# A change to a kernel

A Trainium2 kernel in Tile for eight cores. Each change is traced through the code before it is run; then its result is given, and at the end why.

## The inputs

From the reference program:

~~~python
kernel_name = 'mk_adaln_d1_jaxref_r2_a84835'
~~~

The reference program's inputs, by name, type and shape, before any split over the cores:

~~~text
L0_attn_x: bfloat16 [4, 2048, 512]
L0_attn_W_kv_down: bfloat16 [512, 128]
L0_attn_W_k_up: bfloat16 [128, 512]
L0_attn_W_v_up: bfloat16 [128, 512]
L0_attn_W_q: bfloat16 [512, 512]
L0_attn_W_q_rope: bfloat16 [512, 32]
L0_attn_W_k_rope: bfloat16 [128, 32]
L0_attn_W_o: bfloat16 [512, 512]
L0_ffn_W_r: bfloat16 [512, 512]
L0_ffn_W_k: bfloat16 [512, 512]
L0_ffn_W_v: bfloat16 [512, 512]
L0_ffn_mu_r: bfloat16 [512]
L0_ffn_mu_k: bfloat16 [512]
L0_c: bfloat16 [4, 512]
L0_wmod: bfloat16 [512, 3072]
~~~

## The kernel

This version passes the check below.

~~~python
import numpy as np
import concourse.bass as bass
from concourse import mybir
F32 = mybir.dt.float32
BF16 = mybir.dt.bfloat16
ACT = mybir.ActivationFunctionType
OP = mybir.AluOpType
T = 2048
D = 512
NH = 16
def input_shard_spec():
    return {
        "L0_attn_x": (("core_a", "core_b"), None, None),
        "L0_c": (("core_a", "core_b"), None),
    }
def _tables():
    inv = 1.0 / 10000.0 ** (np.arange(0, 32, 2, dtype=np.float32) / 32)
    fr = np.outer(np.arange(T, dtype=np.float32), inv.astype(np.float32)).astype(np.float32)
    cos, sin = np.cos(fr).T, np.sin(fr).T
    cs = np.concatenate([cos, cos, -sin, sin], axis=0).astype(np.float32)
    sel = np.zeros((2, 128, 2), np.float32)
    sel[0, :, 0] = 1.0
    sel[1, :, 1] = 1.0
    return np.ascontiguousarray(cs), sel
def kernel(tc, ins, outs):
    nc = tc.nc
    out = outs[0]
    x_d = ins["L0_attn_x"]
    cs_np, sel_np = _tables()
    cs_d = nc.inline_tensor(cs_np, name="rope_cs")
    sel_d = nc.inline_tensor(sel_np, name="half_sel")
    pid = nc.partition_id()
    half = pid % 2
    peer = pid + 1 - 2 * half
    offs = [512 * half, 512 * (3 - half), 512 * (1 - half), 1024 * (1 - half)]
    from contextlib import ExitStack
    with ExitStack() as st:
        E = st.enter_context
        cst = E(tc.tile_pool(name="cst", bufs=1))
        tmp = E(tc.tile_pool(name="tmp", bufs=2))
        ptp = E(tc.tile_pool(name="ptp", bufs=4))
        post = E(tc.tile_pool(name="post", bufs=1))
        ps_s = E(tc.tile_pool(name="ps_s", bufs=2, space=bass.MemoryType.PSUM))
        ps_a = E(tc.tile_pool(name="ps_a", bufs=1, space=bass.MemoryType.PSUM))
        ps_m = E(tc.tile_pool(name="ps_m", bufs=2, space=bass.MemoryType.PSUM))
        dr = E(tc.tile_pool(name="dr", bufs=1, space=bass.MemoryType.DRAM))
        cnt = [0]
        def mtile(shape, dt=F32):
            cnt[0] += 1
            return ps_m.tile(shape, dt, tag="m", name=f"m{cnt[0]}")
        x_own = cst.tile([128, 8, D], BF16, name="x_own")
        tabs = {}
        sel = cst.tile([128, 2], F32, name="sel")
        def xsrc(j):
            return x_d[0, bass.ds(offs[j], 512), :].rearrange("(t p) d -> p t d", p=128)
        nc.sync.dma_start(out=x_own[:, 0:4, :], in_=xsrc(0))
        cT = cst.tile([128, 4], BF16, name="cT")
        nc.scalar.dma_start(out=cT[:], in_=ins["L0_c"][:, :].rearrange("o (k p) -> p (o k)", p=128))
        wm_v = ins["L0_wmod"][:, :].rearrange("(k p) n -> p k n", p=128)
        def load_w(name, key, cols, eng):
            t = cst.tile([128, 4, cols], BF16, name=name)
            eng.dma_start(out=t[:], in_=ins[key][:, :].rearrange("(k p) n -> p k n", p=128))
            return t
        wms = {}
        def load_wm(n, eng):
            wms[n] = tmp.tile([128, 4, 512], BF16, tag="ld", name=f"wm{n}", bufs=4)
            eng.dma_start(out=wms[n][:], in_=wm_v[:, :, 512 * n:512 * (n + 1)])
        load_wm(0, nc.scalar)
        load_wm(1, nc.scalar)
        wkvd = load_w("wkvd", "L0_attn_W_kv_down", 128, nc.sync)
        wku = cst.tile([128, 512], BF16, name="wku")
        nc.sync.dma_start(out=wku[:], in_=ins["L0_attn_W_k_up"][:, :])
        wvu = cst.tile([128, 512], BF16, name="wvu")
        nc.sync.dma_start(out=wvu[:], in_=ins["L0_attn_W_v_up"][:, :])
        wkr = cst.tile([128, 64], BF16, name="wkr")
        nc.sync.dma_start(out=wkr[:, 0:32], in_=ins["L0_attn_W_k_rope"][:, :])
        wqr = cst.tile([128, 4, 64], BF16, name="wqr")
        nc.sync.dma_start(out=wqr[:, :, 0:32], in_=ins["L0_attn_W_q_rope"][:, :].rearrange("(k p) n -> p k n", p=128))
        wq = load_w("wq", "L0_attn_W_q", 512, nc.sync)
        nc.sync.dma_start(out=sel[:], in_=sel_d[bass.ds(half, 1), :, :].rearrange("o p n -> p (o n)"))
        def load_tab(j):
            tabs[j] = tmp.tile([64, 512], F32, tag="tab", name=f"tab{j}")
            nc.sync.dma_start(out=tabs[j][:], in_=cs_d[:, bass.ds(offs[j], 512)])
        load_tab(0)
        load_tab(1)
        nc.sync.dma_start(out=x_own[:, 4:8, :], in_=xsrc(1))
        xt = {0: x_own[:, 0:4, :], 1: x_own[:, 4:8, :]}
        wo = load_w("wo", "L0_attn_W_o", 512, nc.sync)
        muk = cst.tile([128, 4], BF16, name="muk")
        mur = cst.tile([128, 4], BF16, name="mur")
        nc.sync.dma_start(out=muk[:], in_=ins["L0_ffn_mu_k"][:].rearrange("(k p) -> p k", p=128))
        nc.sync.dma_start(out=mur[:], in_=ins["L0_ffn_mu_r"][:].rearrange("(k p) -> p k", p=128))
        ident = cst.tile([128, 128], BF16, name="ident")
        nc.gpsimd.memset(ident[:], 0.0)
        nc.gpsimd.affine_select(out=ident[:], in_=ident[:], compare_op=OP.not_equal, fill=1.0, base=0, pattern=[[-1, 128]], channel_multiplier=1)
        mhalf = cst.tile([128, 8], F32, name="mhalf")
        nc.gpsimd.memset(mhalf[:], -0.5)
        nc.vector.tensor_copy(wkr[:, 32:48], wkr[:, 16:32])
        nc.vector.tensor_copy(wkr[:, 48:64], wkr[:, 0:16])
        nc.vector.tensor_copy(wqr[:, :, 32:48], wqr[:, :, 16:32])
        nc.vector.tensor_copy(wqr[:, :, 48:64], wqr[:, :, 0:16])
        cth = cst.tile([128, 4], F32, name="cth")
        nc.scalar.activation(cth[:], cT[:], ACT.Tanh, scale=0.5)
        sT = cst.tile([128, 4], BF16, name="sT")
        ch = cst.tile([128, 4], F32, name="ch")
        nc.vector.tensor_scalar(ch[:], cT[:], 0.5, None, OP.mult)
        nc.vector.scalar_tensor_tensor(sT[:], cth[:], 1.0, ch[:], OP.add, OP.mult)
        sTb = cst.tile([128, 4, 128], BF16, name="sTb")
        nc.vector.tensor_copy(sTb[:], sT[:].unsqueeze(2).broadcast_to([128, 4, 128]))
        mods = cst.tile([128, 16], F32, name="mods")
        def colmods(n, dst0, plus):
            p = mtile([128, 4])
            for j in range(4):
                for k in range(4):
                    nc.tensor.matmul(p[:, j:j + 1], wms[n][:, k, 128 * j:128 * (j + 1)], sT[:, k:k + 1], start=(k == 0), stop=(k == 3))
            nc.vector.tensor_scalar(mods[:, dst0:dst0 + 4], p[:], plus, None, OP.add)
        wz = ptp.tile([128, 512], BF16, tag="pt", name="wz")
        nc.vector.memset(wz[:], 0.0)
        wp = mtile([128, 512])
        for _ in range(20):
            nc.tensor.matmul(wp[:], wz[:, 0:128], wz[:], start=True, stop=True)
        colmods(0, 0, 0.0)
        colmods(1, 4, 1.0)
        gab = cst.tile([128, D], BF16, name="gab")
        gbb = cst.tile([128, D], BF16, name="gbb")
        wop = wo
        def gate_row(n, dst, k2):
            p = mtile([128, D])
            for k in range(4):
                nc.tensor.matmul(p[:], sTb[:, k, :], wms[n][:, k, :], start=(k == 0), stop=(k == 3))
            sg = post.tile([128, D], BF16, tag="d", name=f"sg{n}", bufs=2)
            nc.vector.tensor_scalar(sg[:], p[:], 0.0, 2.0, OP.is_ge, OP.mult)
            nc.vector.tensor_scalar(sg[:], sg[:], -1.0, None, OP.add)
            ab = post.tile([128, D], F32, tag="u", name=f"ab{n}")
            nc.vector.tensor_tensor(ab[:], p[:], sg[:], OP.mult)
            yield
            nc.vector.tensor_scalar(ab[:], ab[:], 0.25, k2, OP.max, OP.mult)
            nc.vector.tensor_tensor(dst[:], ab[:], sg[:], OP.mult)
            yield
        wT = {}
        def ffn_weight(name, key):
            nat = tmp.tile([128, 4, D], BF16, tag="ld", name=f"nat_{name}", bufs=4)
            nc.sync.dma_start(out=nat[:], in_=ins[key][:, :].rearrange("(k p) n -> p k n", p=128))
            t = cst.tile([128, 4, D], BF16, name=f"wT_{name}")
            wT[name] = t
            def step(c):
                def f():
                    p = mtile([128, 4, 128], BF16)
                    for k in range(4):
                        nc.tensor.transpose(p[:, k, :], nat[:, k, 128 * c:128 * (c + 1)], ident[:])
                    if name == "v":
                        nc.vector.tensor_tensor(t[:, c, :], p[:].rearrange("p a b -> p (a b)"), gbb[:], OP.mult)
                    else:
                        nc.vector.tensor_copy(t[:, c, :], p[:].rearrange("p a b -> p (a b)"))
                return f
            return [step(c) for c in range(4)]
        kp = cst.tile([128, 8, T], BF16, name="kp")
        qp = cst.tile([128, 8, 1024], BF16, name="qp")
        qf = qp
        vp = cst.tile([128, 16, NH, 33], BF16, name="vp")
        nc.gpsimd.memset(vp[:, :, :, 32:33], 1.0)
        done = set()
        def need(*tags):
            while not all(t in done for t in tags):
                yield "W"
        def mark(tag):
            done.add(tag)
        ctx = [dict() for _ in range(4)]
        def evac(j, n, o, i):
            if j < 2 and n % 2 == 0:
                nc.scalar.copy(o, i)
            else:
                nc.vector.tensor_copy(o, i)
        def pro_h(j):
            x, cx = xt[j], ctx[j]
            mv = tmp.tile([128, 4, 2], F32, tag="mv", name=f"mv{j}")
            ve = tmp.tile([128, 4], F32, tag="ve", name=f"ve{j}")
            rs = tmp.tile([128, 4], F32, tag="rs", name=f"rs{j}")
            xn = tmp.tile([128, 4, D], BF16, tag="xn", name=f"xn{j}", bufs=1)
            for t in range(4):
                bs = tmp.tile([128, 6], F32, tag="bs", name=f"bs{j}_{t}")
                nc.vector.bn_stats(bs[:], x[:, t, :])
                nc.vector.bn_aggr(mv[:, t, :], bs[:])
                if t == 1 and j:
                    yield
            nc.vector.tensor_scalar(ve[:], mv[:, :, 1], 1e-5, None, OP.add)
            nc.gpsimd.tensor_tensor(rs[:], ve[:], mhalf[:, 0:4], OP.pow)
            yield
            for t in range(4):
                nc.vector.tensor_scalar(xn[:, t, :], x[:, t, :], mv[:, t, 0:1], rs[:, t:t + 1], OP.subtract, OP.mult)
            yield
            hT = tmp.tile([128, 4, 512], BF16, tag="hT", name=f"hT{j}")
            cx["hT"] = hT
            for c in range(4):
                p = mtile([128, 4, 128], BF16)
                for t in range(4):
                    nc.tensor.transpose(p[:, t, :], xn[:, t, 128 * c:128 * (c + 1)], ident[:])
                o = hT[:, c, :]
                i = p[:].rearrange("p a b -> p (a b)")
                if c % 2 == 0:
                    nc.scalar.activation(o, i, ACT.Identity, bias=mods[:, c:c + 1], scale=mods[:, 4 + c:5 + c])
                else:
                    nc.vector.tensor_scalar(o, i, mods[:, 4 + c:5 + c], mods[:, c:c + 1], OP.mult, OP.add)
                yield
            p = mtile([128, 512])
            for c in range(4):
                nc.tensor.matmul(p[:], wkvd[:, c, :], hT[:, c, :], start=(c == 0), stop=(c == 3))
            ck = tmp.tile([128, 512], BF16, tag="ck", name=f"ck{j}")
            nc.vector.tensor_copy(ck[:], p[:])
            cx["ck"] = ck
            mark(("ck", j))
            yield
            mark(("cks", j))
            incs[f"ck{j}"] = cc.remote_dma_broadcast_einops(gck[j], ck[:], remote_sem=cc.sems[10 + j], repeat="R p f -> S R p f")
        def pro_recv():
            for j in range(2):
                cc.wait_inc(cc.sems[10 + j], incs[f"ck{j}"], acquire=[gck[j]])
            for j, sl in ((3, 1 - half), (2, 0)):
                if j == 3:
                    load_tab(3)
                ck = tmp.tile([128, 512], BF16, tag="cko", name=f"ck{j}")
                src = gck_t[bass.ds(sl, 1), :, :, :] if j == 3 else gck_t[0:1, :, :, :]
                src = src.rearrange("a (b h) p f -> a b h p f", h=2)[:, bass.ds(pid // 2, 1), bass.ds(1 - half, 1)]
                nc.sync.dma_start(out=ck[:], in_=src.rearrange("a b h p f -> p (a b h f)"))
                ctx[j]["ck"] = ck
        def rope(which, j):
            cx, c0 = ctx[j], 512 * j
            p = mtile([128, 512])
            if which == "k":
                nc.tensor.matmul(p[0:64, :], wkr[:], cx["ck"][:], start=True, stop=True)
            else:
                for c in range(4):
                    nc.tensor.matmul(p[0:64, :], wqr[:, c, :], cx["hT"][:, c, :], start=(c == 0), stop=(c == 3))
            t1 = tmp.tile([32, 512], F32, tag="t1", name=f"t1{which}{j}", bufs=1)
            t2 = tmp.tile([32, 512], F32, tag="t2", name=f"t2{which}{j}", bufs=1)
            nc.vector.tensor_tensor(t1[:], p[0:32, :], tabs[j][0:32, :], OP.mult)
            nc.vector.tensor_tensor(t2[:], p[32:64, :], tabs[j][32:64, :], OP.mult)
            r = tmp.tile([32, 512], BF16, tag="rp", name=f"rp{which}{j}")
            nc.vector.tensor_tensor(r[:], t1[:], t2[:], OP.add)
            dst = kp if which == "k" else qp
            for a in (32, 96):
                nc.sync.dma_start(out=dst[a:a + 32, :, c0:c0 + 512], in_=r[:].unsqueeze(1).broadcast_to([32, 8, 512]))
        def up(which, j):
            cx, c0 = ctx[j], 512 * j
            u = tmp.tile([128, 4, 512], BF16, tag="up", name=f"up{which}{j}")
            for m in range(4):
                p = mtile([128, 512])
                if which == "k":
                    nc.tensor.matmul(p[:], wku[:, 128 * m:128 * (m + 1)], cx["ck"][:], start=True, stop=True)
                else:
                    for c in range(4):
                        nc.tensor.matmul(p[:], wq[:, c, 128 * m:128 * (m + 1)], cx["hT"][:, c, :], start=(c == 0), stop=(c == 3))
                evac(j, m, u[:, m, :], p[:])
                if m < 3:
                    yield
            dst = kp if which == "k" else qp
            for a in range(4):
                lo = 64 * (a % 2)
                nc.sync.dma_start(out=dst[lo:lo + 32, (a // 2)::2, c0:c0 + 512], in_=u[32 * a:32 * (a + 1), :, :])
            yield
        def pro_k(j):
            rope("k", j)
            yield
            yield from up("k", j)
        def pro_q(j):
            rope("q", j)
            yield
            yield from up("q", j)
        def pro_v(j):
            for t in range(4):
                p = mtile([128, 512])
                nc.tensor.matmul(p[:], ctx[j]["ck"][:, 128 * t:128 * (t + 1)], wvu[:], start=True, stop=True)
                evac(j, t, vp[:, 4 * j + t, :, 0:32], p[:].rearrange("p (h d) -> p h d", d=32))
                yield
        def s_qf(p):
            def f():
                t = tmp.tile([128, 512], BF16, tag="qft", name=f"qft{p}", bufs=1)
                nc.vector.tensor_scalar(t[:], qp[:, p, 512:1024], sel[:, 0:1], None, OP.mult)
                u = tmp.tile([128, 512], BF16, tag="qfu", name=f"qfu{p}", bufs=1)
                nc.vector.tensor_scalar(u[:], qp[:, p, 0:512], sel[:, 1:2], None, OP.mult)
                nc.vector.tensor_tensor(qf[:, p, 0:512], t[:], u[:], OP.add)
            return f
        olow = [cst.tile([128, NH, 33], F32, name=f"olow{i}") for i in range(4)]
        ohx = [cst.tile([128, NH, 33], F32, name=f"ohx{i}") for i in range(4)]
        def segment(kind, i, on_start=None, on_end=None):
            def setup():
                if on_start:
                    on_start()
                if kind == "L":
                    return qp[:, :, 128 * i:128 * (i + 1)]
                if kind == "F":
                    return qf[:, :, 128 * i:128 * (i + 1)]
                return qp[:, :, 512 + 128 * i:512 + 128 * (i + 1)]
            if kind == "L":
                kts, diag = [i] + list(range(i)), i
            elif kind == "F":
                kts, diag = [12, 13, 14, 15], -1
            else:
                kts, diag = [4 + i] + list(range(4, 4 + i)) + [0, 1, 2, 3, 8, 9, 10, 11], 4 + i
            blocks = [(p, kt) for p in range(8) for kt in kts]
            c = {"acc": None, "q": None}
            out_groups = []
            for g0 in range(0, len(blocks), 4):
                out_groups.append(group(kind, i, g0, blocks, diag, c, setup, on_end))
            return out_groups
        def group(kind, i, g0, blocks, diag, c, setup, on_end):
            grp = blocks[g0:g0 + 4]
            st = {}
            def score():
                if g0 == 0:
                    c["q"] = setup()
                q = c["q"]
                s = ps_s.tile([128, 2, 512], F32, tag="s", name=f"s{kind}{i}_{g0}")
                for b, (p, kt) in enumerate(grp):
                    for h in range(2):
                        nc.tensor.matmul(
                            s[:, h, 128 * b:128 * (b + 1)],
                            kp[64 * h:64 * (h + 1), p, 128 * kt:128 * (kt + 1)],
                            q[64 * h:64 * (h + 1), p, :],
                            start=True, stop=True,
                        )
                pt = ptp.tile([128, 2, 512], BF16, tag="pt", name=f"pt{kind}{i}_{g0}")
                nc.scalar.activation(pt[:], s[:], ACT.Exp, scale=0.125)
                for b, (p, kt) in enumerate(grp):
                    if kt == diag:
                        a = pt[:, :, 128 * b:128 * (b + 1)]
                        nc.gpsimd.affine_select(out=a, in_=a, compare_op=OP.is_ge, fill=0.0, base=0, pattern=[[0, 2], [1, 128]], channel_multiplier=-1)
                st["pt"] = pt
            def pv():
                pt = st["pt"]
                total = 4 * (len(blocks) // 8) * 2
                for b, (p, kt) in enumerate(grp):
                    n = g0 + b
                    part = p // 4
                    if n % (len(blocks) // 2) == 0:
                        c["acc"] = [ps_a.tile([128, 512], F32, tag=f"acc{r}", name=f"acc{kind}{i}_{part}_{r}") for r in range(2)]
                        c["n"] = 0
                    acc = c["acc"]
                    for h in range(2):
                        hd = 2 * p + h
                        for r in range(2):
                            nc.tensor.matmul(
                                acc[r][:, 33 * (hd - 8 * part):33 * (hd - 8 * part + 1)],
                                pt[64 * r:64 * (r + 1), h, 128 * b:128 * (b + 1)], vp[64 * r:64 * (r + 1), kt, hd, :],
                                start=(c["n"] == 0), stop=(c["n"] == total - 1), skip_group_check=True,
                            )
                        c["n"] += 1
                    if c["n"] == total:
                        finish_half(kind, i, part, acc)
                if g0 + 4 >= len(blocks) and on_end:
                    on_end()
            return score, pv
        def finish_half(kind, i, part, acc):
            a0, a1 = (acc[r][:, 0:264].rearrange("p (h d) -> p h d", d=33) for r in range(2))
            lo, hx = olow[i][:, 8 * part:8 * part + 8, :], ohx[i][:, 8 * part:8 * part + 8, :]
            if kind == "L":
                nc.vector.tensor_copy(lo, a0)
                nc.vector.tensor_tensor(lo, a1, lo, OP.add)
            elif kind == "F":
                nc.vector.tensor_copy(hx, a0)
                nc.vector.tensor_tensor(hx, a1, hx, OP.add)
                nc.vector.scalar_tensor_tensor(lo, hx, sel[:, 1:2], lo, OP.mult, OP.add)
            else:
                nc.vector.scalar_tensor_tensor(hx, hx, sel[:, 0:1], a0, OP.mult, OP.add)
                nc.vector.tensor_tensor(hx, a1, hx, OP.add)
        h2 = [cst.tile([128, 4, 513], BF16, name=f"h2_{s}") for s in range(2)]
        x2s = [x_own[:, r, :] for r in range(8)]
        def post_attn(hi, i, tail=False):
            o = ohx[i] if hi else olow[i]
            r = 4 * hi + i
            c = {}
            rc = post.tile([128, NH, 1], F32, tag="rc", name=f"rc{r}")
            nc.vector.reciprocal(rc[:], o[:, :, 32:33])
            an = post.tile([128, NH, 32], BF16, tag="an", bufs=2, name=f"an{r}")
            (nc.vector if tail else nc.gpsimd).tensor_tensor(an[:], o[:, :, 0:32], rc[:].broadcast_to([128, NH, 32]), OP.mult)
            yield
            p = mtile([128, 4, 128], BF16)
            anf = an[:].rearrange("p h d -> p (h d)")
            for k in range(4):
                nc.tensor.transpose(p[:, k, :], anf[:, 128 * k:128 * (k + 1)], ident[:])
            aT = post.tile([128, 4, 128], BF16, tag="aT", bufs=2, name=f"aT{r}")
            nc.vector.tensor_copy(aT[:], p[:])
            yield
            p = mtile([128, D])
            for k in range(4):
                nc.tensor.matmul(p[:], aT[:, k, :], wop[:, k, :], start=(k == 0), stop=(k == 3))
            x2 = x2s[r]
            nc.vector.tensor_tensor(x2, p[:], x2, OP.add)
            bs = post.tile([128, 6], F32, tag="bs2", bufs=2, name=f"bs2{r}")
            nc.vector.bn_stats(bs[:], x2)
            mv = post.tile([128, 2], F32, tag="mv2", bufs=3, name=f"mv2{r}")
            nc.vector.bn_aggr(mv[:], bs[:])
            ve = post.tile([128, 1], F32, tag="ve2", bufs=2, name=f"ve2{r}")
            nc.vector.tensor_scalar(ve[:], mv[:, 1:2], 1e-5, None, OP.add)
            rs = post.tile([128, 1], F32, tag="rs2", bufs=3, name=f"rs2{r}")
            nc.gpsimd.tensor_tensor(rs[:], ve[:], mhalf[:, 0:1], OP.pow)
            yield
            xn = post.tile([128, D], BF16, tag="xn2", bufs=2, name=f"xn2{r}")
            nc.vector.tensor_scalar(xn[:], x2, mv[:, 0:1], rs[:], OP.subtract, OP.mult)
            yield
            p = mtile([128, 4, 128], BF16)
            for k in range(4):
                nc.tensor.transpose(p[:, k, :], xn[:, 128 * k:128 * (k + 1)], ident[:])
            for k in range(4):
                nc.vector.tensor_scalar(h2[hi][:, k, 1 + 128 * i:1 + 128 * (i + 1)], p[:, k, :], mods[:, 12 + k:13 + k], mods[:, 8 + k:9 + k], OP.mult, OP.add)
            mark(("a", hi, i))
            yield
        gath = [dr.tile([8, 128, D], BF16, name=f"gath{r}") for r in range(8)]
        def post_ffn(hi, i):
            r = 4 * hi + i
            c = {}
            cur = h2[hi][:, :, 1 + 128 * i:1 + 128 * (i + 1)]
            prv = h2[hi][:, :, 128 * i:128 * (i + 1)]
            yield from need(("a", hi, i), ("a", hi, i - 1) if i else ("halo", hi))
            d = post.tile([128, 4, 128], BF16, tag="d", bufs=2, name=f"d{r}")
            nc.gpsimd.tensor_tensor(d[:], cur, prv, OP.subtract)
            yield
            for nm, mu in (("k", muf[:, 0:4]), ("r", muf[:, 4:8])):
                xk = post.tile([128, 4, 128], BF16, tag="x" + nm, bufs=2, name=f"x{nm}{r}")
                for k in range(4):
                    nc.vector.scalar_tensor_tensor(xk[:, k, :], d[:, k, :], mu[:, k:k + 1], prv[:, k, :], OP.mult, OP.add)
                c[nm] = xk
                yield
            p = mtile([128, 4, 128])
            for m in range(4):
                for k in range(4):
                    nc.tensor.matmul(p[:, m, :], wT["k"][:, k, 128 * m:128 * (m + 1)], c["k"][:, k, :], start=(k == 0), stop=(k == 3))
            yield
            rl = post.tile([128, 4, 128], BF16, tag="rl", name=f"rl{r}")
            nc.scalar.activation(rl[:], p[:], ACT.Relu)
            ka = post.tile([128, 4, 128], BF16, tag="ka", bufs=2, name=f"ka{r}")
            nc.vector.tensor_tensor(ka[:], rl[:], rl[:], OP.mult)
            yield
            p = mtile([128, D])
            for k in range(4):
                nc.tensor.matmul(p[:], c["r"][:, k, :], wT["r"][:, k, :], start=(k == 0), stop=(k == 3))
            yield
            th = post.tile([128, D], BF16, tag="th", bufs=2, name=f"th{r}")
            nc.scalar.activation(th[:], p[:], ACT.Tanh, scale=0.5)
            yield
            p = mtile([128, D])
            for k in range(4):
                nc.tensor.matmul(p[:], ka[:, k, :], wT["v"][:, k, :], start=(k == 0), stop=(k == 3))
            u = post.tile([128, D], F32, tag="u", name=f"u{r}")
            nc.vector.scalar_tensor_tensor(u[:], th[:], 1.0, p[:], OP.add, OP.mult)
            ob = post.tile([128, D], BF16, tag="ob", name=f"ob{r}", bufs=3)
            nc.vector.tensor_tensor(ob[:], u[:], x2s[r], OP.add)
            yield
            send(r, ob)
            mark(("s", r))
        gck_t = dr.tile([2, 8, 128, 512], BF16, name="gck")
        gck = [gck_t[0], gck_t[1]]
        halo_l = cst.tile([128, 8, 4], BF16, name="halo_l")
        halo_h = cst.tile([128, 8, 4], BF16, name="halo_h")
        cc = E(tc.collective(replica_groups=[list(range(8))], shared_outs=[g[:] for g in gath] + [halo_l[:], halo_h[:], gck_t[:]], sems=12))
        incs = {}
        def send(r, ob):
            incs[r] = cc.remote_dma_broadcast_einops(gath[r][:], ob[:], remote_sem=cc.sems[r], repeat="R p f -> S R p f")
        def store(hi, i):
            def f():
                r = 4 * hi + i
                cc.wait_inc(cc.sems[r], incs[r], acquire=[gath[r][:]])
                g = gath[r][:].rearrange("(b h) p f -> h b p f", h=2)
                for hf in range(2):
                    t0 = (512 * (3 - hf) if hi else 512 * hf) + 128 * i
                    nc.sync.dma_start(out=out[:, t0:t0 + 128, :], in_=g[hf])
            return f
        muf = cst.tile([128, 8], F32, name="muf")
        nc.vector.tensor_copy(muf[:, 0:4], muk[:])
        nc.vector.tensor_copy(muf[:, 4:8], mur[:])
        def run(*gens):
            for g in gens:
                for _ in g:
                    pass
        run(pro_h(0), pro_k(0), pro_q(0), pro_v(0))
        for n in (2, 3, 4, 5):
            load_wm(n, nc.sync)
        def g_mods():
            yield from gate_row(2, gab, 1.0)
            mark("mk")
            for k in range(4):
                nc.vector.tensor_tensor(wo[:, k, :], wo[:, k, :], gab[:], OP.mult)
                if k % 2:
                    yield
            colmods(3, 8, 0.0)
            mark("mr")
            yield
            colmods(4, 12, 1.0)
            yield
            yield from gate_row(5, gbb, 0.5)
            mark("mv")
        hsem = {}
        def halo(hi):
            yield from need(("a", hi, 3))
            hs = post.tile([128, 4], BF16, tag="hs", name=f"hs{hi}")
            nc.vector.tensor_copy(hs[:].unsqueeze(2), h2[hi][:, :, 512:513])
            yield
            hb = (halo_l, halo_h)[hi]
            n = cc.remote_dma_broadcast_einops(hb[:], hs[:], remote_sem=cc.sems[8 + hi], repeat="R p c -> S p R c")
            for _ in range(8):
                yield
            cc.wait_inc(cc.sems[8 + hi], n, acquire=[hb[:]])
            pr = post.tile([128, 4], BF16, tag="pr", name=f"pr{hi}")
            nc.sync.dma_start(out=pr[:], in_=hb[:].rearrange("p (b h) c -> p b h c", h=2)[:, bass.ds(pid // 2, 1), bass.ds(1 - half, 1), :].rearrange("p b h c -> p (b h c)"))
            for _ in range(5):
                yield
            col = h2[hi][:, :, 0:1]
            if hi == 0:
                nc.vector.tensor_scalar(col, pr[:].unsqueeze(2), sel[:, 1:2], None, OP.mult)
            else:
                t = post.tile([128, 4, 1], F32, tag="prt", name="prt")
                nc.vector.tensor_scalar(t[:], pr[:].unsqueeze(2), sel[:, 0:1], None, OP.mult)
                nc.vector.scalar_tensor_tensor(col, h2[0][:, :, 512:513], sel[:, 1:2], t[:], OP.mult, OP.add)
            mark(("halo", hi))
            yield
        def stores(hi, i):
            yield from need(("s", 4 * hi + i))
            for _ in range(10):
                yield
            store(hi, i)()
            yield
        active, waiting = [], []
        WIDTH = [4]
        def add(*gens):
            waiting.extend(gens)
        def seq(*parts):
            for p in parts:
                if callable(p):
                    p()
                    yield
                elif isinstance(p, int):
                    for _ in range(p):
                        yield
                else:
                    yield from p
        def stage():
            for _ in range(64):
                while len(active) < WIDTH[0] and waiting:
                    active.append(waiting.pop(0))
                if not active:
                    return False
                g = active.pop(0)
                try:
                    r = next(g)
                except StopIteration:
                    continue
                active.append(g)
                if r != "W":
                    return True
            return False
        def drain():
            while stage():
                pass
            assert not active and not waiting
        def steps(fs):
            for f in fs:
                f()
                yield
        def ffn_w(name, key):
            yield from need("m" + name)
            yield from steps(ffn_weight(name, key))
        def f_start():
            drain()
            for p in range(8):
                s_qf(p)()
            load_tab(2)
            add(up("k", 1), pro_v(1), pro_k(2), pro_v(2))
            add(g_mods())
            for nm, key in (("k", "L0_ffn_W_k"), ("r", "L0_ffn_W_r"), ("v", "L0_ffn_W_v")):
                add(ffn_w(nm, key))
        def low_done():
            add(post_attn(0, 3), post_attn(0, 0), halo(0), post_attn(0, 1), post_attn(0, 2))
            add(post_ffn(0, 1), post_ffn(0, 2), post_ffn(0, 0), post_ffn(0, 3))
            add(*[stores(0, i) for i in (1, 2, 0, 3)])
        def h3_done():
            add(post_attn(1, 3), halo(1))
        def h0_done():
            add(post_attn(1, 0), post_ffn(1, 0), stores(1, 0))
        def h1_done():
            add(post_attn(1, 1), post_ffn(1, 1), stores(1, 1))
        groups = []
        for i in (3, 0, 1, 2):
            groups += segment("L", i)
        for i in (3, 0, 1, 2):
            groups += segment("F", i, on_start=f_start if i == 3 else None, on_end=low_done if i == 2 else None)
        hend = {3: h3_done, 0: h0_done, 1: h1_done}
        for i in (3, 0, 1, 2):
            groups += segment("H", i, on_start=drain if i == 3 else None, on_end=hend.get(i))
        add(pro_h(1))
        add(seq(need(("ck", 1)), lambda: rope("k", 1), pro_q(1)))
        add(seq(need(("cks", 1)), 6, pro_recv, 2, pro_k(3), pro_v(3)))
        DEPTH = 2
        E(tc.manual_schedule(engines={mybir.EngineType.PE, mybir.EngineType.Activation, mybir.EngineType.DVE, mybir.EngineType.Pool, mybir.EngineType.SP}))
        credit = 0.0
        for n, (score, pv) in enumerate(groups):
            score()
            credit += 2 if n < 20 or n >= 52 else 1.5
            while credit >= 1:
                stage()
                credit -= 1
            if n >= DEPTH:
                groups[n - DEPTH][1]()
        for n in range(len(groups) - DEPTH, len(groups)):
            groups[n][1]()
        add(post_attn(1, 2, True))
        drain()
        add(post_ffn(1, 2), post_ffn(1, 3))
        drain()
        for i in range(2, 4):
            store(1, i)()
~~~

## The check

Each version is built for the chip and then run in the instruction-level simulator with its race detector on. The run must end, and the outputs must be finite and agree with the reference within bounds. A version can fail by a data race, a semaphore race, a deadlock, NaN or inf, wrong values, a read of memory that it has not written, or a refusal by the build. The simulator fills memory that was never written with NaN and refuses most reads of bytes that still belong to an earlier tile. Tile gives a tile its slot at its first write; tiles of one tag take their slots in the order in which the code first writes them, while other ready work may be reordered; a deadlock over slots is found when the kernel is built.

## Change 1, to the kernel above

~~~diff
--- before.py
+++ after.py
@@ -45,6 +45,13 @@
         ps_m = E(tc.tile_pool(name="ps_m", bufs=2, space=bass.MemoryType.PSUM))
         dr = E(tc.tile_pool(name="dr", bufs=1, space=bass.MemoryType.DRAM))
         cnt = [0]
+        pe_cols = [0]
+        def mm(o, l, r, **kw):
+            pe_cols[0] += r.shape[-1]
+            nc.tensor.matmul(o, l, r, **kw)
+        def tr(o, i):
+            pe_cols[0] += 128
+            nc.tensor.transpose(o, i, ident[:])
         def mtile(shape, dt=F32):
             cnt[0] += 1
             return ps_m.tile(shape, dt, tag="m", name=f"m{cnt[0]}")
@@ -53,7 +60,8 @@
         sel = cst.tile([128, 2], F32, name="sel")
         def xsrc(j):
             return x_d[0, bass.ds(offs[j], 512), :].rearrange("(t p) d -> p t d", p=128)
-        nc.sync.dma_start(out=x_own[:, 0:4, :], in_=xsrc(0))
+        for e, t in ((nc.sync, 0), (nc.scalar, 2)):
+            e.dma_start(out=x_own[:, t:t + 2, :], in_=x_d[0, bass.ds(offs[0] + 128 * t, 256), :].rearrange("(t p) d -> p t d", p=128))
         cT = cst.tile([128, 4], BF16, name="cT")
         nc.scalar.dma_start(out=cT[:], in_=ins["L0_c"][:, :].rearrange("o (k p) -> p (o k)", p=128))
         wm_v = ins["L0_wmod"][:, :].rearrange("(k p) n -> p k n", p=128)
@@ -112,12 +120,12 @@
             p = mtile([128, 4])
             for j in range(4):
                 for k in range(4):
-                    nc.tensor.matmul(p[:, j:j + 1], wms[n][:, k, 128 * j:128 * (j + 1)], sT[:, k:k + 1], start=(k == 0), stop=(k == 3))
+                    mm(p[:, j:j + 1], wms[n][:, k, 128 * j:128 * (j + 1)], sT[:, k:k + 1], start=(k == 0), stop=(k == 3))
             nc.vector.tensor_scalar(mods[:, dst0:dst0 + 4], p[:], plus, None, OP.add)
         wz = ptp.tile([128, 512], BF16, tag="pt", name="wz")
         nc.vector.memset(wz[:], 0.0)
         wp = mtile([128, 512])
-        for _ in range(20):
+        for _ in range(24):
             nc.tensor.matmul(wp[:], wz[:, 0:128], wz[:], start=True, stop=True)
         colmods(0, 0, 0.0)
         colmods(1, 4, 1.0)
@@ -127,7 +135,7 @@
         def gate_row(n, dst, k2):
             p = mtile([128, D])
             for k in range(4):
-                nc.tensor.matmul(p[:], sTb[:, k, :], wms[n][:, k, :], start=(k == 0), stop=(k == 3))
+                mm(p[:], sTb[:, k, :], wms[n][:, k, :], start=(k == 0), stop=(k == 3))
             sg = post.tile([128, D], BF16, tag="d", name=f"sg{n}", bufs=2)
             nc.vector.tensor_scalar(sg[:], p[:], 0.0, 2.0, OP.is_ge, OP.mult)
             nc.vector.tensor_scalar(sg[:], sg[:], -1.0, None, OP.add)
@@ -147,7 +155,7 @@
                 def f():
                     p = mtile([128, 4, 128], BF16)
                     for k in range(4):
-                        nc.tensor.transpose(p[:, k, :], nat[:, k, 128 * c:128 * (c + 1)], ident[:])
+                        tr(p[:, k, :], nat[:, k, 128 * c:128 * (c + 1)])
                     if name == "v":
                         nc.vector.tensor_tensor(t[:, c, :], p[:].rearrange("p a b -> p (a b)"), gbb[:], OP.mult)
                     else:
@@ -194,7 +202,7 @@
             for c in range(4):
                 p = mtile([128, 4, 128], BF16)
                 for t in range(4):
-                    nc.tensor.transpose(p[:, t, :], xn[:, t, 128 * c:128 * (c + 1)], ident[:])
+                    tr(p[:, t, :], xn[:, t, 128 * c:128 * (c + 1)])
                 o = hT[:, c, :]
                 i = p[:].rearrange("p a b -> p (a b)")
                 if c % 2 == 0:
@@ -204,14 +212,17 @@
                 yield
             p = mtile([128, 512])
             for c in range(4):
-                nc.tensor.matmul(p[:], wkvd[:, c, :], hT[:, c, :], start=(c == 0), stop=(c == 3))
+                mm(p[:], wkvd[:, c, :], hT[:, c, :], start=(c == 0), stop=(c == 3))
             ck = tmp.tile([128, 512], BF16, tag="ck", name=f"ck{j}")
             nc.vector.tensor_copy(ck[:], p[:])
             cx["ck"] = ck
             mark(("ck", j))
             yield
+            if j:
+                send_ck(j)
+        def send_ck(j):
             mark(("cks", j))
-            incs[f"ck{j}"] = cc.remote_dma_broadcast_einops(gck[j], ck[:], remote_sem=cc.sems[10 + j], repeat="R p f -> S R p f")
+            incs[f"ck{j}"] = cc.remote_dma_broadcast_einops(gck[j], ctx[j]["ck"][:], remote_sem=cc.sems[10 + j], repeat="R p f -> S R p f")
         def pro_recv():
             for j in range(2):
                 cc.wait_inc(cc.sems[10 + j], incs[f"ck{j}"], acquire=[gck[j]])
@@ -227,10 +238,10 @@
             cx, c0 = ctx[j], 512 * j
             p = mtile([128, 512])
             if which == "k":
-                nc.tensor.matmul(p[0:64, :], wkr[:], cx["ck"][:], start=True, stop=True)
+                mm(p[0:64, :], wkr[:], cx["ck"][:], start=True, stop=True)
             else:
                 for c in range(4):
-                    nc.tensor.matmul(p[0:64, :], wqr[:, c, :], cx["hT"][:, c, :], start=(c == 0), stop=(c == 3))
+                    mm(p[0:64, :], wqr[:, c, :], cx["hT"][:, c, :], start=(c == 0), stop=(c == 3))
             t1 = tmp.tile([32, 512], F32, tag="t1", name=f"t1{which}{j}", bufs=1)
             t2 = tmp.tile([32, 512], F32, tag="t2", name=f"t2{which}{j}", bufs=1)
             nc.vector.tensor_tensor(t1[:], p[0:32, :], tabs[j][0:32, :], OP.mult)
@@ -246,10 +257,10 @@
             for m in range(4):
                 p = mtile([128, 512])
                 if which == "k":
-                    nc.tensor.matmul(p[:], wku[:, 128 * m:128 * (m + 1)], cx["ck"][:], start=True, stop=True)
+                    mm(p[:], wku[:, 128 * m:128 * (m + 1)], cx["ck"][:], start=True, stop=True)
                 else:
                     for c in range(4):
-                        nc.tensor.matmul(p[:], wq[:, c, 128 * m:128 * (m + 1)], cx["hT"][:, c, :], start=(c == 0), stop=(c == 3))
+                        mm(p[:], wq[:, c, 128 * m:128 * (m + 1)], cx["hT"][:, c, :], start=(c == 0), stop=(c == 3))
                 evac(j, m, u[:, m, :], p[:])
                 if m < 3:
                     yield
@@ -269,7 +280,7 @@
         def pro_v(j):
             for t in range(4):
                 p = mtile([128, 512])
-                nc.tensor.matmul(p[:], ctx[j]["ck"][:, 128 * t:128 * (t + 1)], wvu[:], start=True, stop=True)
+                mm(p[:], ctx[j]["ck"][:, 128 * t:128 * (t + 1)], wvu[:], start=True, stop=True)
                 evac(j, t, vp[:, 4 * j + t, :, 0:32], p[:].rearrange("p (h d) -> p h d", d=32))
                 yield
         def s_qf(p):
@@ -309,6 +320,8 @@
             def score():
                 if g0 == 0:
                     c["q"] = setup()
+                if kind == "F" and i == 3 and g0 // 4 + 2 < 8:
+                    s_qf(g0 // 4 + 2)()
                 q = c["q"]
                 s = ps_s.tile([128, 2, 512], F32, tag="s", name=f"s{kind}{i}_{g0}")
                 for b, (p, kt) in enumerate(grp):
@@ -377,13 +390,13 @@
             p = mtile([128, 4, 128], BF16)
             anf = an[:].rearrange("p h d -> p (h d)")
             for k in range(4):
-                nc.tensor.transpose(p[:, k, :], anf[:, 128 * k:128 * (k + 1)], ident[:])
+                tr(p[:, k, :], anf[:, 128 * k:128 * (k + 1)])
             aT = post.tile([128, 4, 128], BF16, tag="aT", bufs=2, name=f"aT{r}")
             nc.vector.tensor_copy(aT[:], p[:])
             yield
             p = mtile([128, D])
             for k in range(4):
-                nc.tensor.matmul(p[:], aT[:, k, :], wop[:, k, :], start=(k == 0), stop=(k == 3))
+                mm(p[:], aT[:, k, :], wop[:, k, :], start=(k == 0), stop=(k == 3))
             x2 = x2s[r]
             nc.vector.tensor_tensor(x2, p[:], x2, OP.add)
             bs = post.tile([128, 6], F32, tag="bs2", bufs=2, name=f"bs2{r}")
@@ -400,7 +413,7 @@
             yield
             p = mtile([128, 4, 128], BF16)
             for k in range(4):
-                nc.tensor.transpose(p[:, k, :], xn[:, 128 * k:128 * (k + 1)], ident[:])
+                tr(p[:, k, :], xn[:, 128 * k:128 * (k + 1)])
             for k in range(4):
                 nc.vector.tensor_scalar(h2[hi][:, k, 1 + 128 * i:1 + 128 * (i + 1)], p[:, k, :], mods[:, 12 + k:13 + k], mods[:, 8 + k:9 + k], OP.mult, OP.add)
             mark(("a", hi, i))
@@ -424,7 +437,7 @@
             p = mtile([128, 4, 128])
             for m in range(4):
                 for k in range(4):
-                    nc.tensor.matmul(p[:, m, :], wT["k"][:, k, 128 * m:128 * (m + 1)], c["k"][:, k, :], start=(k == 0), stop=(k == 3))
+                    mm(p[:, m, :], wT["k"][:, k, 128 * m:128 * (m + 1)], c["k"][:, k, :], start=(k == 0), stop=(k == 3))
             yield
             rl = post.tile([128, 4, 128], BF16, tag="rl", name=f"rl{r}")
             nc.scalar.activation(rl[:], p[:], ACT.Relu)
@@ -433,14 +446,14 @@
             yield
             p = mtile([128, D])
             for k in range(4):
-                nc.tensor.matmul(p[:], c["r"][:, k, :], wT["r"][:, k, :], start=(k == 0), stop=(k == 3))
+                mm(p[:], c["r"][:, k, :], wT["r"][:, k, :], start=(k == 0), stop=(k == 3))
             yield
             th = post.tile([128, D], BF16, tag="th", bufs=2, name=f"th{r}")
             nc.scalar.activation(th[:], p[:], ACT.Tanh, scale=0.5)
             yield
             p = mtile([128, D])
             for k in range(4):
-                nc.tensor.matmul(p[:], ka[:, k, :], wT["v"][:, k, :], start=(k == 0), stop=(k == 3))
+                mm(p[:], ka[:, k, :], wT["v"][:, k, :], start=(k == 0), stop=(k == 3))
             u = post.tile([128, D], F32, tag="u", name=f"u{r}")
             nc.vector.scalar_tensor_tensor(u[:], th[:], 1.0, p[:], OP.add, OP.mult)
             ob = post.tile([128, D], BF16, tag="ob", name=f"ob{r}", bufs=3)
@@ -473,8 +486,6 @@
                 for _ in g:
                     pass
         run(pro_h(0), pro_k(0), pro_q(0), pro_v(0))
-        for n in (2, 3, 4, 5):
-            load_wm(n, nc.sync)
         def g_mods():
             yield from gate_row(2, gab, 1.0)
             mark("mk")
@@ -497,13 +508,11 @@
             yield
             hb = (halo_l, halo_h)[hi]
             n = cc.remote_dma_broadcast_einops(hb[:], hs[:], remote_sem=cc.sems[8 + hi], repeat="R p c -> S p R c")
-            for _ in range(8):
-                yield
+            yield 8
             cc.wait_inc(cc.sems[8 + hi], n, acquire=[hb[:]])
             pr = post.tile([128, 4], BF16, tag="pr", name=f"pr{hi}")
             nc.sync.dma_start(out=pr[:], in_=hb[:].rearrange("p (b h) c -> p b h c", h=2)[:, bass.ds(pid // 2, 1), bass.ds(1 - half, 1), :].rearrange("p b h c -> p (b h c)"))
-            for _ in range(5):
-                yield
+            yield 4
             col = h2[hi][:, :, 0:1]
             if hi == 0:
                 nc.vector.tensor_scalar(col, pr[:].unsqueeze(2), sel[:, 1:2], None, OP.mult)
@@ -515,12 +524,12 @@
             yield
         def stores(hi, i):
             yield from need(("s", 4 * hi + i))
-            for _ in range(10):
-                yield
+            yield 10
             store(hi, i)()
             yield
         active, waiting = [], []
-        WIDTH = [4]
+        clock = [0]
+        LAG = [2]
         def add(*gens):
             waiting.extend(gens)
         def seq(*parts):
@@ -529,39 +538,53 @@
                     p()
                     yield
                 elif isinstance(p, int):
-                    for _ in range(p):
-                        yield
+                    yield p
                 else:
                     yield from p
         def stage():
-            for _ in range(64):
-                while len(active) < WIDTH[0] and waiting:
-                    active.append(waiting.pop(0))
+            while len(active) < 6 and waiting:
+                active.append([waiting.pop(0), 0])
+            for _ in range(2 * len(active)):
                 if not active:
-                    return False
-                g = active.pop(0)
+                    break
+                e = active.pop(0)
+                if e[1] > clock[0]:
+                    active.append(e)
+                    continue
                 try:
-                    r = next(g)
+                    r = next(e[0])
                 except StopIteration:
+                    if waiting:
+                        active.append([waiting.pop(0), 0])
                     continue
-                active.append(g)
+                active.append(e)
                 if r != "W":
+                    e[1] = clock[0] + (LAG[0] if r is None else r)
                     return True
             return False
-        def drain():
-            while stage():
-                pass
-            assert not active and not waiting
+        def drain(lag=None):
+            keep, LAG[0] = LAG[0], lag or LAG[0]
+            idle = 0
+            while active or waiting:
+                if stage():
+                    idle = 0
+                else:
+                    clock[0] += 1
+                    idle += 1
+                    assert idle < 50
+            LAG[0] = keep
         def steps(fs):
             for f in fs:
                 f()
                 yield
         def ffn_w(name, key):
             yield from need("m" + name)
-            yield from steps(ffn_weight(name, key))
+            fs = ffn_weight(name, key)
+            yield 4
+            yield from steps(fs)
         def f_start():
             drain()
-            for p in range(8):
+            for p in range(2):
                 s_qf(p)()
             load_tab(2)
             add(up("k", 1), pro_v(1), pro_k(2), pro_v(2))
@@ -586,18 +609,25 @@
         hend = {3: h3_done, 0: h0_done, 1: h1_done}
         for i in (3, 0, 1, 2):
             groups += segment("H", i, on_start=drain if i == 3 else None, on_end=hend.get(i))
+        def late_loads():
+            for n in (2, 3, 4, 5):
+                load_wm(n, nc.sync)
         add(pro_h(1))
+        add(seq(3, lambda: send_ck(0), late_loads))
         add(seq(need(("ck", 1)), lambda: rope("k", 1), pro_q(1)))
-        add(seq(need(("cks", 1)), 6, pro_recv, 2, pro_k(3), pro_v(3)))
+        add(seq(need(("cks", 1), ("cks", 0)), 4, pro_recv, 2, pro_k(3), pro_v(3)))
         DEPTH = 2
         E(tc.manual_schedule(engines={mybir.EngineType.PE, mybir.EngineType.Activation, mybir.EngineType.DVE, mybir.EngineType.Pool, mybir.EngineType.SP}))
-        credit = 0.0
+        credit = 0
         for n, (score, pv) in enumerate(groups):
             score()
-            credit += 2 if n < 20 or n >= 52 else 1.5
-            while credit >= 1:
-                stage()
-                credit -= 1
+            clock[0] += 1
+            credit = min(credit + (1400 if n < 20 else 800 if n < 52 else 1100), 2000)
+            while credit > 0:
+                c0 = pe_cols[0]
+                if not stage():
+                    break
+                credit -= max(pe_cols[0] - c0, 150)
             if n >= DEPTH:
                 groups[n - DEPTH][1]()
         for n in range(len(groups) - DEPTH, len(groups)):
~~~

### Trace

1. The diff, in order.
 - `mm` and `tr` wrap PE calls and count columns in `pe_cols`; operands are unchanged.
 - The first half of `x_own` arrives as two DMAs, on sync and scalar.
 - Warm-up goes from 20 to 24 matmuls.
 - `send_ck` is split out of `pro_h`; core chunk 0 is sent later (`sems[10]`, `gck[0]`).
 - `s_qf` for p = 2..7 moves into F segment i=3's `score`.
 - The `load_wm` calls for 2..5 (tag `ld`, 4 slots) move to `late_loads`.
 - `halo` and `stores` yield clock delays.
 - `stage`/`drain` get width 6, a clock and `LAG` 2. The main loop's credit now counts PE columns. This reorders users of PSUM tag `m` (2 slots).

2. x_own. `for e, t in ((nc.sync, 0), (nc.scalar, 2))` loads rows offs[0]..+255 into columns 0:2 and +256..+511 into 2:4. Together they cover `0:4` once. `bass.ds` on the scalar queue uses the same expression, which is lowered to that engine's registers. Tile makes the statistics wait on both. Warm-up rewrites one bank with start=True each time and is never read. Both close.

3. Does `s_qf` still precede its readers, given `qf = qp`? Segment F has 8·4 = 32 blocks and groups of 4, so group g0 reads only p = g0/4. `f_start` makes p 0 and 1. Group 0 makes 2, group 2 makes 4, group 5 makes 7; groups 6 and 7 make none. Every p is written two groups ahead. The overwritten `qp[:, p, 0:512]` was read by L, whose 20 scores all precede; H reads only 512:1024. Closed by that group arithmetic.

4. Send of ck0. `send_ck(0)` runs from a seq after delay 3, and reads `ctx[0]["ck"]`. Tag `ck` has two slots and two tiles, so nothing overwrites it. `pro_recv` now needs both `("cks", 1)` and `("cks", 0)`, so `incs["ck0"]` exists. Separate semaphores 10 and 11 keep the waits apart.

5. Late loads. wm2..wm5 follow wm0 and wm1, whose `colmods` readers are already traced. `g_mods` is added in `f_start` after `drain()`, hence after the loads. `nat_k` follows `"mk"`, after wm2's readers; `nat_r` follows wm3's, and `nat_v` comes after all. Is `gab` applied to `wo` before `post_attn`? `low_done` fires at the pv of group 51, executed at n=53. H's first score at n=52 drains everything first. Closed.

6. PSUM space: `ps_s` 2·2 banks, `ps_a` 2, `ps_m` 2, giving 8, which the Trainium skill gives as all the banks per partition. Tag `m` therefore has two slots. Which generators hold one across a yield? Only `post_ffn`: its k matmuls, then `yield`, then `nc.scalar.activation(rl[:], p[:], ACT.Relu)`; and the r matmuls, `yield`, then Tanh. Question: can two be held while a third tile is written, with a score group between that write and the releasing activation?

7. Run the scheduler from n=54. Groups: L 20, F 32, then H i=3 has 24 (n=52..75). Credit reaches its cap 2000 with `active` empty. Costs: 150, or 512 for four transposes, or 2048 for a 4×512 or 16×128 matmul step. Active: P3, P0, H, P1, P2, F1 (P = post_attn low, H = halo, F = post_ffn low).
 - n=54: four P first steps. n=56: four P transposes, credit −48.
 - n=58: P3 projection, −48. n=59: P0, −996. n=60: P1, −1944. n=62: P2, −1792.
 - n=64, 65: the four xn steps. n=66: P3, P0, P1 finish h2, H copies `hs`, F1 makes `d`. n=67: P2 finishes h2.
 - n=68: F1 makes `xk`; P3, P0, P1 end and F2, F0, F3 enter; H sends, ready at 76; F2 and F3 make `d`. F0 waits on the halo.
 - n=70: F1 makes `xr`, F2 and F3 make `xk`.
 - n=72: F1's k matmuls, ready again at 74. n=73: F2 and F3 make `xr`. n=74: F1's Relu frees its slot.

8. The critical trips.
 - n=75: credit 2000; F2's k matmuls take one slot, credit −48, ready at 77.
 - n=76: credit 1052; H waits and loads `pr` (902); F3 is next and ready: its k matmuls take the second slot, credit −1146, ready at 78.
 - n=77: credit −46, so no stage runs. `h3_done` only appends to `waiting`.
 - n=78: credit 1054. Queue front: stores(0,1) yields "W", then F1, ready since 76. It runs `mm(p[:], c["r"][:, k, :], ...)`, a third `m` tile, with F2's and F3's unread. Credit −994.
 - n=79: `score()` is issued first, with its Exp; only then does credit 106 let F2's Relu be issued.

9. Does anything break the wait? `manual_schedule` lists PE and Activation, taken as keeping traced order. The Trainium skill gives PE matmuls as program order and ScalarE as strict FIFO. PE order: F2 k, score 76, F3 k, scores 77 and 78, F1 r, score 79. ACT order: Exp 78, Exp 79, Relu of F2. F1's r matmul needs a slot, freed only by the Relu of F2 or F3. Both stand behind Exp 79 on ACT. Exp 79 reads `s` from score 79, which stands behind F1's r matmul on PE. That is a cycle, whichever slot the allocator would prefer, since both are occupied. `ps_s` slots do not help: score 79 cannot be issued past F1.

10. Did the old schedule have the same exposure? It used width 4 and, in H, two stages per group, with no minimum lag, so a holder's activation came after at most three other steps; whether phases aligned is decided by its counts, and it passes. The new 2-clock lag plus a negative credit stretches a hold over whole groups (n=75 to n=79).

11. Remaining: `drain`'s `idle < 50` exceeds the longest delay, 10. `halo(1)` reads h2[0] column 512, written at n=66. Both close.

12. Weighing: data moves, loads and sends close. The slot cycle around n=78 follows on every core from build-time Python counts. Only reordering inside the manually scheduled engines would avoid it. The forecast is a slot deadlock, reported when the kernel is built.

Verdict before the run: it deadlocks (chance of passing: 13 in 100).

### Result

The version deadlocked.

~~~text
concourse.bass_interp.DeadlockException: Deadlock detected!
Tile aT1_2463 (needed by I-2464, InstTensorCopy from kernel.py::395) is waiting for a slot of tag 'aT' of pool 'post' (bufs=2); all of that tag's slots are held by aT0_2456, aT3_2449.
Tile m80_2527 (needed by I-2528, InstMatmult from kernel.py::51) is waiting for a slot of tag 'm' of pool 'ps_m' (bufs=2); all of that tag's slots are held by m78_2458, m79_2465.
If the tiles on a line above must be live at the same time, raise bufs= for their tag or give some of them another tag.
Core 0, ins I-2471, InstTensorCopy from kernel.py::395 deadlocked waiting for instruction I-2464, InstTensorCopy from kernel.py::395 to start in instruction I-2471
Core 0, ins I-2529, InstMatmult from kernel.py::51 deadlocked waiting for instruction I-2528, InstMatmult from kernel.py::51 to start in instruction I-2529
Core 0, ins I-2530, InstMatmult from kernel.py::51 deadlocked waiting for instruction I-2529, InstMatmult from kernel.py::51 to start in instruction I-2530
Core 0, ins I-2532, InstTensorTensor from kernel.py::401 deadlocked waiting for instruction I-2531, InstMatmult from kernel.py::51 to complete in instruction I-2532
Core 0, ins I-2532, InstTensorTensor from kernel.py::401 deadlocked waiting for instruction I-2471, InstTensorCopy from kernel.py::395 to start in instruction I-2532
Core 0, ins I-2534, InstBNStats from kernel.py::403 deadlocked waiting for instruction I-2532, InstTensorTensor from kernel.py::401 to complete in instruction I-2534
Core 0, ins I-2536, InstBNStatsAggregate from kernel.py::405 deadlocked waiting for instruction I-2534, InstBNStats from kernel.py::403 to complete in instruction I-2536
Core 0, ins I-2538, InstTensorScalarPtr from kernel.py::407 deadlocked waiting for instruction I-2536, InstBNStatsAggregate from kernel.py::405 to complete in instruction I-2538
Core 0, ins I-2540, InstTensorTensor from kernel.py::409 deadlocked waiti
~~~

## Trying a fix

The message, cut at its end, names the aT and m tags, a fault earlier than step 8's. `len(active) < 6` admits all four low `post_attn` together. At n=56 they trace transposes and aT copies 3, 0, 1, 2. Tiles aT3 and aT0 fill aT, so copy I-2464 into aT1 waits, leaving m78 unread; copy I-2471 stands behind it on DVE, leaving m79 unread. P3's projection I-2528 would free aT3 but needs m80. Four holders also exceed the three slots of mv2 and rs2. In `post_ffn`, ka and th have two slots, and two yields hold m unread, as in step 8. A repair must bound holders to two per kind and read each m tile within its step. More slots would cost SBUF, while width 4 could still run three `post_ffn`.

~~~diff
--- before.py
+++ after.py
@@ -379,4 +379,14 @@
         h2 = [cst.tile([128, 4, 513], BF16, name=f"h2_{s}") for s in range(2)]
         x2s = [x_own[:, r, :] for r in range(8)]
+        def paired(f):
+            live = [0]
+            def g(*a):
+                while live[0] == 2:
+                    yield "W"
+                live[0] += 1
+                yield from f(*a)
+                live[0] -= 1
+            return g
+        @paired
         def post_attn(hi, i, tail=False):
             o = ohx[i] if hi else olow[i]
@@ -420,4 +430,5 @@
             yield
         gath = [dr.tile([8, 128, D], BF16, name=f"gath{r}") for r in range(8)]
+        @paired
         def post_ffn(hi, i):
             r = 4 * hi + i
@@ -439,5 +450,4 @@
                 for k in range(4):
                     mm(p[:, m, :], wT["k"][:, k, 128 * m:128 * (m + 1)], c["k"][:, k, :], start=(k == 0), stop=(k == 3))
-            yield
             rl = post.tile([128, 4, 128], BF16, tag="rl", name=f"rl{r}")
             nc.scalar.activation(rl[:], p[:], ACT.Relu)
@@ -448,5 +458,4 @@
             for k in range(4):
                 mm(p[:], c["r"][:, k, :], wT["r"][:, k, :], start=(k == 0), stop=(k == 3))
-            yield
             th = post.tile([128, D], BF16, tag="th", bufs=2, name=f"th{r}")
             nc.scalar.activation(th[:], p[:], ACT.Tanh, scale=0.5)
~~~

At most two `post_attn` and two `post_ffn` hold tiles, and each tag they keep across a yield has at least two slots. Every m tile that the generators write is read in its own step, so each slot's release is traced before its next writer. A waiting generator depends only on earlier entries of the queue, so `drain` should end. No space is added. The remaining risk is another fault hidden by the deadlock, in the moved sends or loads, which appear ordered. Chance of passing: 85 in 100.

The patched version passed the check.

The run confirms that the build now orders every instruction and that the outputs agree; the patched version was not run on a chip. The patch cures the fault. It gives up the overlap of a third and fourth `post_attn` or `post_ffn`, and the step between matmuls and activation in `post_ffn`, while width, clock and column credit stay. The two removed yields were not tested alone, so neither removal is proven necessary. Nor must the holders be bounded to two, as the try says: with `WIDTH = [4]` the passing kernel runs P3, P0 and P1 at once on two `aT` slots. P1's copy waits there too, but it leaves one `m` slot for P3's projection, which then frees aT3.

## Why change 1 failed

The rule, tiles of one tag sharing `bufs` slots, comes from the check's text and the message. A slot is safe to wait for when its release is traced before the waiting write and that release does not itself wait, through another tag or its engine's order, on something traced after that write. The earlier kernel's `WIDTH = [4]` admitted P3, P0, the halo and P1, so P3 had to finish, its projection included, before P2's transposes were traced.

On a chip. The build stops while the instructions are being ordered, so no program exists and nothing reaches a chip.

The trace in hindsight. The outcome was reached by a wrong cause. The trace blamed `post_ffn` and Exp order; the message names `aT` and `m` in `post_attn`. Step 7 had the deciding order, "n=56: four P transposes" then "n=58: P3 projection", but no step counted four `aT` tiles against bufs=2. Step 6's "Only `post_ffn`" looks at where the reader is traced: the copies of P1 and P2 are traced before their yield, yet their `m` tiles stay held past it, because P1's copy cannot start without an `aT` slot and P2's is queued behind it. Step 3's "Every p is written two groups ahead" holds for p 2 to 7 only; `f_start` makes p 0 and 1 just before group 0's score, which still closes the point.

Step 12's "The slot cycle around n=78 follows on every core" is not what stopped the build, though its forecast of a slot deadlock at the build holds. Ordering stops at the projection traced at n=58, so the cycle of steps 8 and 9 was never reached. The patched version reads each `m` tile of `post_ffn` within its own step, so three `m` tiles cannot overlap that way.

To carry over. When a change widens a round-robin of generators or delays their next steps, count for every tag, SBUF as well as PSUM, how many tiles are live across each yield against its `bufs`, and check whether the step that frees one tag needs a slot of another.
